# A change to a kernel

A Trainium2 kernel in raw Bass. Each change is traced through the code before it is run; then its result is given, and at the end why.

## The inputs

From the reference program:

~~~python
kernel_name = 'mk_seq_postln_d1_jaxref_r4_40f791'
~~~

The reference program's inputs, by name, type and shape:

~~~text
L0_attn_hidden_states: float32 [16, 512, 256]
L0_attn_Wq: float32 [256, 256]
L0_attn_bq: float32 [256]
L0_attn_Wk: float32 [256, 256]
L0_attn_bk: float32 [256]
L0_attn_Wv: float32 [256, 256]
L0_attn_bv: float32 [256]
L0_attn_Wo: float32 [256, 256]
L0_attn_bo: float32 [256]
L0_ffn_w_gate: float32 [704, 256]
L0_ffn_w_up: float32 [704, 256]
L0_ffn_w_down: float32 [256, 704]
~~~

## The kernel

This version passes the check below.

~~~python
from contextlib import ExitStack
import concourse.bass as bass
from concourse import mybir
F32 = mybir.dt.float32
F32R = mybir.dt.float32r
BF16 = mybir.dt.bfloat16
U8 = mybir.dt.uint8
U32 = mybir.dt.uint32
I32 = mybir.dt.int32
ALU = mybir.AluOpType
ACT = mybir.ActivationFunctionType
AX_X = mybir.AxisListType.X
P = 128
T = 4
HD = 16
BLK = 16
FEPS = 1e-6
LN_EPS = 1e-5
TINY = 1e-12
SHY = 1.0 + 2.0 ** -22
NEWTON = 3
BOWL = (4.0 / 3.0) ** 0.5
STEP = 8.0
FLOOR = 84.0
LN_OPS = 4 + 3 * NEWTON
LN_SLOTS = {2: (1, 5), 3: (0, 3, 6), 4: (0, 2, 4, 6), 7: (0, 1, 2, 3, 4, 5, 6)}
LN_A = ((0, 32, 2), (32, 16, 2), (48, 16, 4))
LN_B = ((0, 32, 2), (32, 16, 2), (48, 8, 4), (56, 4, 7), (60, 4, 7))
def need(eng, sem, count):
    if not (isinstance(count, int) and count <= 0):
        eng.wait_ge(sem, count)
def layer_kernel(nc, x_tok, x_feat, Wq, bq, Wk, bk, Wv, bv, Wo, bo, w_ffn, I, out):
    D, TOK = x_feat.shape
    NT = TOK // P
    NS = NT // T
    KC = D // P
    HB = P // HD
    NH = D // HD
    NW = w_ffn.shape[0]
    IC = NW // 3
    IP = IC * P
    DC = IC // KC
    HALF = I // 2
    NB = I // BLK
    XB = D // BLK
    with ExitStack() as ctx:
        def sb(name, shape, dt=F32):
            return ctx.enter_context(nc.sbuf_tensor(name, shape, dt))
        def sem(name):
            return ctx.enter_context(nc.semaphore(name))
        res = sb("res", [P, NT * D])
        row_sum, row_sq = (sb(f"row_{k}", [P, 2 * NT]) for k in ("sum", "sq"))
        dump = sb("dump", [P, D])
        rstd = sb("rstd", [P, NT])
        nbias = sb("nbias", [P, NT])
        ln_v = sb("ln_v", [P, 8 * T])
        ln_h = sb("ln_h", [P, 8 * T], U32)
        ln_t = sb("ln_t", [P, 8 * T])
        ln_u = sb("ln_u", [P, 8 * T])
        ident = sb("ident", [P, P])
        mask = sb("mask", [P, KC, P])
        qkv_hi = sb("qkv_hi", [P, KC, 3 * D], F32R)
        qkv_lo = sb("qkv_lo", [P, KC, 3 * D], F32R)
        bias_b = sb("bias_b", [P, 2 * D])
        bias_r = sb("bias_r", [P, D], F32R)
        ones_r = sb("ones_r", [P, P], F32R)
        wo = sb("wo", [P, KC, D])
        bo_b = sb("bo_b", [P, D])
        wf_hi = sb("wf_hi", [P, KC, NW * P], F32R)
        wf_lo = sb("wf_lo", [P, KC, NW * P], F32R)
        SCRATCH = 15616
        scratch = sb("scratch", [P, SCRATCH])
        taken = [0]
        rounded = sb("rounded", [P, 20 * KC * P], F32R)
        taken_r = [0]
        def cube_r(a, b):
            at = taken_r[0]
            taken_r[0] = at + a * b
            return rounded[:, at:at + a * b].rearrange("p (a b) -> p a b", a=a)
        def part(words, dt=F32):
            at = taken[0]
            taken[0] = at + words
            assert taken[0] <= SCRATCH
            view = scratch[:, at:at + words]
            return view if dt == F32 else view.bitcast(dt)
        def cube(a, b):
            return part(a * b).rearrange("p (a b) -> p a b", a=a)
        w_qkv = part(KC * 3 * D).rearrange("p (c n) -> p c n", c=KC)
        xt_raw = [cube(KC, P) for _ in range(T)]
        bias_f = scratch[:, taken[0]:taken[0] + D]
        feat = [part(2 * D) for _ in range(2)]
        prob = [part(2 * NH * (HD + 1)).rearrange("p (h e) -> p h e", e=HD + 1) for _ in range(2)]
        v_sb = [part(D) for _ in range(2)]
        hmax, hsum, hrec = ([part(2 * NH) for _ in range(2)] for _ in range(3))
        kv_m = cube(KC, P)
        until_post = taken[0]
        x_in = [part(D) for _ in range(T)]
        until_x_in = taken[0]
        x_bo = [part(D) for _ in range(T)]
        until_x_bo = taken[0]
        xt_hi = [cube_r(KC, P) for _ in range(T)]
        xt_lo = [cube_r(KC, P) for _ in range(T)]
        qt_hi = [cube_r(KC, P) for _ in range(T)]
        qt_lo = [cube_r(KC, P) for _ in range(T)]
        c_hi = cube_r(KC, D)
        c_lo = cube_r(KC, D)
        w_raw = part(D)
        w_xn = part(D)
        w_y = part(D // 4, U8)
        w_mg, w_c, w_g = (part(D // 2, BF16) for _ in range(3))
        w_q = part(D)
        w_mx, w_sc, w_s2, w_inv = (part(XB) for _ in range(4))
        e_xn = [part(2 * D) for _ in range(2)]
        e_y = [part(D // 2, U8) for _ in range(2)]
        e_mg, e_c, e_g = ([part(D, BF16) for _ in range(2)] for _ in range(3))
        e_mx, e_inv = ([part(2 * XB) for _ in range(2)] for _ in range(2))
        e_s2 = [part(2 * XB) for _ in range(3)]
        xq = part(T * D)
        hc = [part(I // 2, BF16) for _ in range(2)]
        hq = [part(IP) for _ in range(2)]
        taken[0] = taken_r[0] = 0
        xqt_hi = [cube_r(KC, P) for _ in range(2)]
        xqt_lo = [cube_r(KC, P) for _ in range(2)]
        hqt_hi = [cube_r(IC, P) for _ in range(2)]
        hqt_lo = [cube_r(IC, P) for _ in range(2)]
        assert taken_r[0] <= 16 * KC * P
        gated = [part(HALF) for _ in range(2)]
        hid, hxn = ([part(I) for _ in range(2)] for _ in range(2))
        hy = [part(I // 4, U8) for _ in range(2)]
        hmg = [part(I // 2, BF16) for _ in range(2)]
        bmx, binv = ([part(NB) for _ in range(2)] for _ in range(2))
        bs2 = [part(11 * (NB // 11 + 1)).rearrange("p (a b) -> p a b", a=11)[:, :, 0:NB // 11] for _ in range(2)]
        assert taken[0] <= until_post
        taken[0] = until_post
        o_t = [part(D) for _ in range(T)]
        assert taken[0] <= until_x_in
        taken[0] = until_x_in
        hg = [part(I // 2, BF16) for _ in range(2)]
        assert taken[0] <= until_x_bo
        bank = [ctx.enter_context(nc.psum_tensor(f"bank{k}", [P, 512], F32)) for k in range(6)]
        wide = ctx.enter_context(nc.psum_tensor("wide", [P, 1024], F32))
        pqk, pv = bank[0:2], bank[2]
        pqt, pkv = bank[3:5], bank[5]
        pc, po = wide[:, 0:512], wide[:, 512:1024]
        pg, pu = [bank[0], bank[2]], [bank[1], bank[3]]
        pxt, pd = bank[4], bank[5]
        ld_qkv, ld_bias, ld_wo, st_out = [sem(f"ld_qkv{k}") for k in range(3)], [sem("ld_bqk"), sem("ld_bv")], sem("ld_wo"), [sem(f"st_out{k}") for k in range(T)]
        ld_w = sem("ld_w")
        ld_xt = [sem(f"ld_xt{k}") for k in range(T)]
        ld_x = [sem(f"ld_x{k}") for k in range(T)]
        consts = sem("consts")
        wq_hi_s, wq_lo_s, bias_s, opened = sem("wq_hi_s"), sem("wq_lo_s"), sem("bias_s"), sem("opened")
        w_max, w_s2s, w_invs, w_scs, w_xns, w_ys, w_mgs, w_cs, w_gs, w_qs, w_t, w_his, w_los = (
            sem(f"w_{k}") for k in "max s2 inv sc xn y mg c g q t hi lo".split())
        a_xhi, a_xlo, a_xbo, a_seed, a_qk, a_qkv, a_max, a_sub, a_exp, a_v, a_sum, a_rec, a_feat = (
            sem(f"a_{k}") for k in "xhi xlo xbo seed qk qkv max sub exp v sum rec feat".split())
        a_post, a_qhi, a_qlo, a_kvm, a_c, a_chi, a_clo, a_out, a_res, a_sq, a_ln, a_x1 = (
            sem(f"a_{k}") for k in "post qhi qlo kvm c chi clo out res sq ln x1".split())
        e_max, e_s2s, e_invs, e_xns, e_ys, e_mgs, e_cs, e_gs, x_q = (
            sem(f"e_{k}") for k in "max s2 inv xn y mg c g q".split())
        x_t, x_hi, x_lo = sem("x_t"), sem("x_hi"), sem("x_lo")
        gu_a, gu_b, si_a, si_b, h_a, h_b, h_max, h_s2, h_inv, h_xn, h_y, h_mg, h_c, h_g, h_q = (
            sem(f"b_{k}") for k in
            "gua gub sia sib ha hb hmax hs2 hinv hxn hy hmg hc hg hq".split())
        h_t, h_hi, h_lo, d_s, y_s, y_sq, y_ln, y_o = (
            sem(f"b_{k}") for k in "ht hhi hlo d y ysq yln yo".split())
        block = ctx.enter_context(nc.Block())
        A_FROM, A_LOOP, A_TO = -1, (4, NS - 1), NS + 7
        B_FROM, B_LOOP, B_TO = -2, (6, NS - 2), NS + 3
        JOIN = NS + 1
        A_LN, B_LN = 8, 6
        def ready(m, batches, lag):
            starts = [first + count + lag + -(-LN_OPS // pace) for first, count, pace in batches]
            spans = [later - start for start, later in zip(starts, starts[1:])] + [batches[-1][1]]
            return [(g, first + k) for g, (first, count, _) in enumerate(batches) for k in range(count)
                    if starts[g] + k * spans[g] // count == m]
        def ln_ops(k, m, batches, lag):
            for g, (first, count, pace) in enumerate(batches):
                slots = LN_SLOTS[pace]
                if k in slots:
                    at = slots.index(k) + pace * (m - first - count - lag)
                    if 0 <= at < LN_OPS:
                        yield at, g
        def live(i, t, ahead=0):
            return not isinstance(i, int) or 0 <= T * i + t + ahead < NT
        def live_seq(i, ahead=0, count=NS):
            return not isinstance(i, int) or 0 <= i + ahead < count
        def pair(i, t, ahead):
            return 2 * i + (t + ahead) // 2, (t + ahead) // 2 % 2
        def run(eng, attention, ffn):
            for i in range(A_FROM, A_LOOP[0]):
                attention(i)
            for i in range(*A_LOOP):
                attention(i)
            for i in range(A_LOOP[1], A_TO):
                for t in range(T):
                    attention(i, [t])
                    if i - JOIN >= B_FROM:
                        ffn(i - JOIN, [t])
            for i in range(A_TO - JOIN, B_LOOP[0]):
                ffn(i)
            for i in range(*B_LOOP):
                ffn(i)
            for i in range(B_LOOP[1], B_TO):
                ffn(i)
        def w_bank(i):
            return pkv if isinstance(i, int) and i > NS else pc
        def rows(m):
            return bass.ds(m * D, D)
        def heads(ap):
            return ap.rearrange("p (h d) -> p h d", d=HD)
        def blocks(ap):
            return ap.rearrange("p (b e) -> p b e", e=BLK)
        def over(ap, n, e=BLK):
            return ap.unsqueeze(2).broadcast_to((P, n, e))
        @block.sync
        def _(sp):
            def weights(k, w):
                sp.dma_start(w_qkv[:, :, k * D:(k + 1) * D],
                             w.rearrange("(c p) n -> p c n", p=P)).then_inc(ld_qkv[k], 16)
            def bias(k, b):
                sp.dma_start(bias_b[:, k * D:(k + 1) * D],
                             b.rearrange("(a n) -> a n", a=1).broadcast_to((P, D))).then_inc(ld_bias[0], 16)
            def loads(i, steps=range(T)):
                for t in steps:
                    m = T * i + t
                    if live(i, t):
                        need(sp, a_xhi, m - T + 1)
                        need(sp, a_xlo, m - T + 1)
                        sp.dma_start(xt_raw[t],
                                     x_feat.rearrange("(c p) n -> p c n", p=P)[:, :, bass.ds(m * P, P)]
                                     ).then_inc(ld_xt[t], 16)
                    if live(i, t, -6):
                        s = (t - 6) % T
                        need(sp, a_xbo, m - 6 - T + 1)
                        sp.dma_start(x_in[s], x_tok[bass.ds((m - 6) * P, P), :]).then_inc(ld_x[s], 16)
            loads(0, [0])
            weights(0, Wq)
            weights(1, Wk)
            bias(0, bq)
            bias(1, bk)
            weights(2, Wv)
            loads(0, [1])
            sp.dma_start(bias_f[0:33:32, :], bv.rearrange("(a n) -> a n", a=1).broadcast_to((2, D))
                         ).then_inc(ld_bias[1], 16)
            loads(0, [2])
            sp.dma_start(w_raw, w_ffn[0, :, :]).then_inc(ld_w, 16)
            loads(0, [3])
            sp.dma_start(wo[:, :, :], Wo.rearrange("(c p) n -> p c n", p=P)).then_inc(ld_wo, 16)
            sp.dma_start(bo_b[:, :], bo.rearrange("(a n) -> a n", a=1).broadcast_to((P, D))).then_inc(ld_wo, 16)
            for i in range(1, A_LOOP[0]):
                loads(i)
            for i in range(*A_LOOP):
                loads(i)
            for i in range(A_LOOP[1], NS + 2):
                loads(i)
            def stores(i):
                for t in range(T):
                    m = T * i + t
                    sp.wait_ge(y_o, m + 1)
                    sp.dma_start(out[bass.ds(m * P, P), :], o_t[t]).then_inc(st_out[t], 16)
            for i in range(0, NS):
                stores(i)
            for t in range(T):
                sp.wait_ge(st_out[t], 16 * NS)
        @block.gpsimd
        def _(pool):
            pool.memset(ident[:, :], 0.0).then_inc(consts, 1)
            pool.memset(mask[:, :, :], 1.0 / (1.0 + FEPS)).then_inc(consts, 1)
            pool.wait_ge(consts, 1)
            pool.affine_select(out=ident[:, :], in_=ident[:, :], compare_op=ALU.not_equal, fill=1.0,
                               base=0, pattern=[[-1, P]], channel_multiplier=1).then_inc(consts, 1)
            band = mask[:, :, :].rearrange("p c (h d) -> p c h d", d=HD)
            pool.wait_ge(consts, 2)
            pool.affine_select(out=band, in_=band, compare_op=ALU.is_ge, fill=0.0, base=0,
                               pattern=[[0, KC], [-HD, HB], [0, HD]], channel_multiplier=1).then_inc(consts, 1)
            pool.wait_ge(consts, 4)
            pool.affine_select(out=band, in_=band, compare_op=ALU.is_ge, fill=0.0, base=HD - 1,
                               pattern=[[0, KC], [HD, HB], [0, HD]], channel_multiplier=-1).then_inc(consts, 1)
            for b in range(2):
                pool.memset(prob[b][:, 0:NH, HD:], FEPS * FEPS / (1.0 + FEPS))
                pool.memset(prob[b][:, NH:, HD:], FEPS)
            pool.memset(bias_r[:, :].bitcast(F32), 0.0)
            pool.memset(ones_r[:, :].bitcast(F32), 0.0).then_inc(consts, 1)
            pool.wait_ge(consts, 6)
            pool.memset(ones_r[0:1, :].bitcast(F32), 1.0)
            pool.memset(ones_r[32:33, :].bitcast(F32), 1.0).then_inc(consts, 1)
            pool.wait_ge(consts, 7)
            pool.memset(hq[0][:, I:IP], 0.0)
            pool.memset(hq[1][:, I:IP], 0.0).then_inc(consts, 1)
            def attention(i, steps=range(T)):
                for t in steps:
                    m = T * i + t
                    if live(i, t, -2):
                        b = t % 2
                        need(pool, a_rec, m - 1)
                        need(pool, a_post, m - 3)
                        pool.tensor_tensor(heads(feat[b]), prob[b][:, :, 0:HD], over(hrec[b], 2 * NH, HD),
                                           ALU.mult).then_inc(a_feat, 1)
                    if live(i, t, 2):
                        s = (t + 2) % T
                        need(pool, a_xhi, m + 3)
                        need(pool, a_qkv, m + 2 - T + 1)
                        pool.tensor_tensor(xt_lo[s], xt_raw[s], xt_hi[s].bitcast(F32),
                                           ALU.subtract).then_inc(a_xlo, 1)
                    if live(i, t, -6):
                        s = (t - 6) % T
                        if isinstance(i, int) and i < A_LOOP[0]:
                            pool.wait_ge(ld_wo, 32)
                        need(pool, ld_x[s], 16 * (i - 1 if t >= 2 else i - 2) + 16)
                        need(pool, a_res, m - 6 - T + 1)
                        pool.tensor_tensor(x_bo[s], x_in[s], bo_b[:, :], ALU.add).then_inc(a_xbo, 1)
                    if t == 2 and live_seq(i, 0, NW):
                        need(pool, w_mgs, i + 1)
                        need(pool, w_gs, i)
                        pool.tensor_tensor(w_c, w_xn, w_mg, ALU.add).then_inc(w_cs, 1)
                    if t == 0 and live_seq(i, 0, NW):
                        need(pool, w_invs, i + 1)
                        need(pool, w_cs, i)
                        need(pool, w_ys, i)
                        pool.tensor_tensor(blocks(w_xn), blocks(w_raw), over(w_inv, XB), ALU.mult).then_inc(w_xns, 1)
                    if t == 3 and live_seq(i, 0, NW):
                        need(pool, w_t, i)
                        need(pool, w_scs, i + 1)
                        need(pool, w_gs, i + 1)
                        pool.tensor_tensor(blocks(w_q), blocks(w_g), over(w_sc, XB), ALU.mult).then_inc(w_qs, 1)
            def ffn(i, steps=range(T)):
                for t in steps:
                    m = T * i + t
                    b, b1 = t % 2, (t + 1) % 2
                    if isinstance(i, int) and (i, t) == (0, 0):
                        pool.wait_ge(a_feat, NT)
                        pool.wait_ge(a_post, NT)
                        pool.wait_ge(a_c, NS)
                    if live(i, t, -2):
                        need(pool, h_xn, m - 1)
                        need(pool, h_g, m - 3)
                        need(pool, h_mg, m - 1)
                        pool.tensor_tensor(hc[b], hxn[b], hmg[b], ALU.add).then_inc(h_c, 1)
                    if live(i, t, 2):
                        s = (t + 2) % T
                        p, e = pair(i, t, 2)
                        half = slice(t % 2 * D, (t % 2 + 1) * D)
                        scales = slice(t % 2 * XB, (t % 2 + 1) * XB)
                        need(pool, e_gs, p + 1)
                        need(pool, x_t, m + 2 - T + 1)
                        pool.tensor_tensor(blocks(xq[:, s * D:(s + 1) * D]), blocks(e_g[e][:, half]),
                                           over(e_s2[p % 3][:, scales], XB), ALU.mult).then_inc(x_q, 1)
                    if live(i, t, -1):
                        need(pool, h_q, m - 2)
                        need(pool, h_c, m - 2)
                        need(pool, h_y, m - 2)
                        need(pool, h_inv, m)
                        pool.tensor_tensor(blocks(hxn[b1]), blocks(hid[b1]), over(binv[b1], NB),
                                           ALU.mult).then_inc(h_xn, 1)
                    if live(i, t, -2):
                        need(pool, h_t, m - 3)
                        need(pool, h_g, m - 1)
                        pool.tensor_tensor(hq[b][:, 0:I].rearrange("p (a c e) -> p a c e", a=11, e=BLK),
                                           hg[b].rearrange("p (a c e) -> p a c e", a=11, e=BLK),
                                           bs2[b].unsqueeze(3).broadcast_to((P, 11, NB // 11, BLK)),
                                           ALU.mult).then_inc(h_q, 1)
                    if t % 2 == 0 and live(i, t, 6):
                        p, e = pair(i, t, 6)
                        need(pool, e_max, p + 1)
                        need(pool, e_invs, p - 2)
                        need(pool, x_q, 2 * (p - 2))
                        pool.tensor_scalar(e_s2[p % 3], e_mx[e], SHY / 6.0, TINY * SHY, ALU.mult, ALU.max).then_inc(e_s2s, 1)
                    if t % 2 and live(i, t, 5):
                        p, e = pair(i, t, 5)
                        need(pool, e_invs, p + 1)
                        need(pool, e_cs, p - 1)
                        need(pool, e_ys, p - 1)
                        pool.tensor_tensor(blocks(e_xn[e]), blocks(res[:, bass.ds(p * 2 * D, 2 * D)]),
                                           over(e_inv[e], 2 * XB), ALU.mult).then_inc(e_xns, 1)
            run(pool, attention, ffn)
        @block.scalar
        def _(act):
            def weights_hi(k):
                cols = slice(k * D, (k + 1) * D)
                act.wait_ge(ld_qkv[k], 16)
                act.activation(qkv_hi[:, :, cols], w_qkv[:, :, cols], ACT.Copy).then_inc(wq_hi_s, 1)
            def x_hi_step(n):
                s = n % T
                need(act, ld_xt[s], 16 * (n // T) + 16)
                need(act, a_qkv, n - T + 1)
                act.activation(xt_hi[s], xt_raw[s], ACT.Copy).then_inc(a_xhi, 1)
            def seed(n):
                act.activation(pqk[n % 2][:, :], bias_b[:, 0:2 * D], ACT.Copy).then_inc(a_seed, 1)
            x_hi_step(0)
            weights_hi(0)
            weights_hi(1)
            act.wait_ge(ld_bias[0], 32)
            act.wait_ge(opened, 1)
            seed(0)
            weights_hi(2)
            act.wait_ge(opened, 2)
            seed(1)
            x_hi_step(1)
            def squares(n, norm, added, sq):
                at = bass.ds(n + norm * NT, 1)
                if norm == 1 and n == 0:
                    act.wait_ge(a_sq, NT)
                need(act, sq, n)
                need(act, added, n + 1)
                act.activation(dump[:, :], res[:, rows(n)], ACT.Square, bias=row_sum[:, at], scale=-1.0 * D,
                               accum_out=row_sq[:, at]).then_inc(sq, 1)
            def normalise(n, dst, ln, count, done):
                need(act, ln, count)
                act.activation(dst, res[:, rows(n)], ACT.Identity, bias=nbias[:, bass.ds(n, 1)],
                               scale=rstd[:, bass.ds(n, 1)]).then_inc(done, 1)
            def attention(i, steps=range(T)):
                for t in steps:
                    m = T * i + t
                    b1 = (t - 1) % 2
                    def q_hi():
                        s = (t - 3) % T
                        need(act, a_post, m - 2)
                        need(act, a_out, m - 3 - T + 1)
                        act.activation(qt_hi[s], pqt[b1][:, 0:KC * P].rearrange("p (c n) -> p c n", c=KC),
                                       ACT.Copy).then_inc(a_qhi, 1)
                    if live(i, t, -1):
                        need(act, a_qkv, m)
                        need(act, a_post, m - 2)
                        act.activation(v_sb[b1], pv[:, 0:D], ACT.Copy).then_inc(a_v, 1)
                    if t == 1 and live_seq(i, 0, NW):
                        need(act, w_mgs, i)
                        need(act, w_xns, i + 1)
                        act.activation(w_y, w_xn, ACT.Square, scale=BOWL).then_inc(w_ys, 1)
                        need(act, w_cs, i)
                        need(act, w_gs, i)
                        need(act, w_ys, i + 1)
                        act.activation(w_mg, w_y, ACT.Copy, bias=FLOOR, scale=STEP).then_inc(w_mgs, 1)
                    if t == 1 and live_seq(i, 0, NW) and live_seq(i, 1, NW):
                        need(act, w_max, i + 1)
                        need(act, w_xns, i + 1)
                        act.dma_start(w_raw, w_ffn.rearrange("j p n -> (j p) n")[bass.ds((i + 1) * P, P), :]
                                      ).then_inc(ld_w, 16)
                    if t < 3 and live(i, t, -3):
                        q_hi()
                    if live(i, t, -1):
                        need(act, a_sub, m)
                        act.activation(prob[b1][:, :, 0:HD], prob[b1][:, :, 0:HD], ACT.Exp).then_inc(a_exp, 1)
                    if m >= 1 and live(i, t, 1):
                        need(act, a_sub, m)
                        seed(m + 1)
                    if t == 3 and live(i, t, -3):
                        q_hi()
                    if m + 2 >= 2 and live(i, t, 2):
                        x_hi_step(m + 2)
                    if t == 2 and live_seq(i, -1):
                        need(act, a_c, i)
                        need(act, a_out, T * (i - 1))
                        act.activation(c_hi[:, :, :], pc.rearrange("p (c n) -> p c n", c=KC),
                                       ACT.Copy).then_inc(a_chi, 1)
                    if t == 0 and live_seq(i, -1, NW):
                        need(act, w_t, i)
                        act.activation(wf_hi[:, :, bass.ds((i - 1) * P, P)],
                                       w_bank(i)[:, 0:D].rearrange("p (c n) -> p c n", c=KC), ACT.Copy).then_inc(w_his, 1)
                    if live(i, t, -8):
                        squares(m - 8, 0, a_res, a_sq)
                    for g, n in ready(m, LN_A, A_LN):
                        normalise(n, res[:, rows(n)], a_ln, LN_OPS * (g + 1), a_x1)
            def ffn(i, steps=range(T)):
                for t in steps:
                    m = T * i + t
                    b, b1 = t % 2, (t + 1) % 2
                    if isinstance(i, int) and (i, t) == (-1, 3):
                        act.wait_ge(a_qkv, NT)
                        act.wait_ge(a_xlo, NT)
                    if isinstance(i, int) and (i, t) == (0, 0):
                        act.wait_ge(a_feat, NT)
                        act.wait_ge(a_post, NT)
                        act.wait_ge(a_c, NS)
                    if isinstance(i, int) and (i, t) == (0, 3):
                        act.wait_ge(a_out, NT)
                        act.wait_ge(a_qlo, NT)
                    if live(i, t, -1):
                        need(act, gu_b, m)
                        need(act, h_b, m - 1)
                        act.activation(gated[1], pg[1][:, 0:HALF], ACT.Silu).then_inc(si_b, 1)
                    if t % 2 == 0 and live(i, t, 4):
                        p, e = pair(i, t, 4)
                        need(act, e_xns, p + 1)
                        need(act, e_mgs, p - 1)
                        act.activation(e_y[e], e_xn[e], ACT.Square, scale=BOWL).then_inc(e_ys, 1)
                    if live(i, t, -6):
                        squares(m - 6, 1, y_s, y_sq)
                    for g, n in ready(m, LN_B, B_LN):
                        need(act, st_out[n % T], 16 * (n // T))
                        normalise(n, o_t[n % T], y_ln, LN_OPS * (g + 1), y_o)
                    if live(i, t):
                        need(act, gu_a, m + 1)
                        need(act, h_a, m)
                        act.activation(gated[0], pg[0][:, 0:HALF], ACT.Silu).then_inc(si_a, 1)
                    if live(i, t, -3):
                        need(act, h_t, m - 2)
                        need(act, d_s, m - 4)
                        act.activation(hqt_hi[b1][:, :, :], wide[:, 0:IP].rearrange("p (c n) -> p c n", c=IC),
                                       ACT.Copy).then_inc(h_hi, 1)
                    if live(i, t, 1):
                        need(act, x_t, m + 2)
                        need(act, gu_b, m)
                        act.activation(xqt_hi[b1][:, :, :], pxt[:, 0:KC * P].rearrange("p (c n) -> p c n", c=KC),
                                       ACT.Copy).then_inc(x_hi, 1)
                    if t % 2 == 0 and live(i, t, 4):
                        p, e = pair(i, t, 4)
                        need(act, e_ys, p + 1)
                        need(act, e_cs, p - 1)
                        need(act, e_gs, p - 1)
                        act.activation(e_mg[e], e_y[e], ACT.Copy, bias=FLOOR, scale=STEP).then_inc(e_mgs, 1)
                    if live(i, t, -1):
                        need(act, h_xn, m)
                        need(act, h_mg, m - 2)
                        act.activation(hy[b1], hxn[b1], ACT.Square, scale=BOWL).then_inc(h_y, 1)
                    if live(i, t, -1):
                        need(act, h_y, m)
                        need(act, h_c, m - 2)
                        need(act, h_g, m - 2)
                        act.activation(hmg[b1], hy[b1], ACT.Copy, bias=FLOOR, scale=STEP).then_inc(h_mg, 1)
            run(act, attention, ffn)
        @block.vector
        def _(dve):
            for k in range(3):
                cols = slice(k * D, (k + 1) * D)
                dve.wait_ge(wq_hi_s, k + 1)
                dve.tensor_tensor(qkv_lo[:, :, cols], w_qkv[:, :, cols], qkv_hi[:, :, cols].bitcast(F32),
                                  ALU.subtract).then_inc(wq_lo_s, 1)
            dve.wait_ge(consts, 6)
            dve.wait_ge(ld_bias[1], 16)
            dve.tensor_copy(bias_r[0:1, :], bias_f[0:1, :]).then_inc(bias_s, 1)
            dve.tensor_copy(bias_r[32:33, :], bias_f[32:33, :]).then_inc(bias_s, 1)
            dve.wait_ge(bias_s, 2)
            dve.tensor_tensor(bias_r[32:33, :], bias_f[32:33, :], bias_r[32:33, :].bitcast(F32),
                              ALU.subtract).then_inc(bias_s, 1)
            def layer_norm(k, g, batches, norm, done, sq):
                n, count, _ = batches[g]
                at = slice(n, n + count)
                stat = slice(n + norm * NT, n + count + norm * NT)
                v, h, t_, u = (x[:, 0:count] for x in (ln_v, ln_h, ln_t, ln_u))
                y = rstd[:, at]
                if k == 0:
                    if norm == 1:
                        dve.wait_ge(a_x1, n + count)
                    dve.wait_ge(sq, n + count)
                    op = dve.tensor_scalar(v, row_sq[:, stat], 1.0 / D ** 3, LN_EPS, ALU.mult, ALU.add)
                else:
                    dve.wait_ge(done, g * LN_OPS + k)
                    if k == 1:
                        op = dve.tensor_scalar(h, v.bitcast(U32), 1, None, ALU.logical_shift_right)
                    elif k == 2:
                        op = dve.tensor_scalar(y.bitcast(I32), h, -1.0, float(0x5F3759DF), ALU.mult, ALU.add)
                    elif k == LN_OPS - 1:
                        op = dve.scalar_tensor_tensor(nbias[:, at], row_sum[:, stat], -1.0 / D, y, ALU.mult, ALU.mult)
                    elif k % 3 == 0:
                        op = dve.scalar_tensor_tensor(t_, y, -0.5, y, ALU.mult, ALU.mult)
                    elif k % 3 == 1:
                        op = dve.tensor_tensor(u, t_, v, ALU.mult)
                    else:
                        op = dve.scalar_tensor_tensor(y, u, 1.5, y, ALU.add, ALU.mult)
                op.then_inc(done, 1)
            def attention(i, steps=range(T)):
                for t in steps:
                    m = T * i + t
                    b, b1 = t % 2, (t - 1) % 2
                    def ln(k):
                        for at, g in ln_ops(k, m, LN_A, A_LN):
                            layer_norm(at, g, LN_A, 0, a_ln, a_sq)
                    def q_lo():
                        s = (t - 3) % T
                        need(dve, a_qhi, m - 2)
                        need(dve, a_out, m - 3 - T + 1)
                        dve.tensor_tensor(qt_lo[s], pqt[b1][:, 0:KC * P].rearrange("p (c n) -> p c n", c=KC),
                                          qt_hi[s].bitcast(F32), ALU.subtract).then_inc(a_qlo, 1)
                    def residual():
                        need(dve, a_xbo, m - 6)
                        need(dve, a_out, m - 6)
                        dve.scalar_tensor_tensor(res[:, rows(m - 7)], po[:, 0:D], 1.0, x_bo[(t - 7) % T], ALU.mult, ALU.add,
                                                 accum_out=row_sum[:, m - 7:m - 6]).then_inc(a_res, 1)
                    if t < 3 and live(i, t, -3):
                        q_lo()
                    if t < 3 and live(i, t, -7):
                        residual()
                    ln(0)
                    if t == 3 and live_seq(i, 1, NW):
                        need(dve, ld_w, 16 * (i + 2))
                        need(dve, w_scs, i + 1)
                        need(dve, w_s2s, i + 1)
                        dve.tensor_reduce(w_mx, blocks(w_raw), axis=AX_X, op=ALU.max,
                                          apply_absolute_value=True).then_inc(w_max, 1)
                    if t == 3 and live_seq(i, 0, NW):
                        need(dve, w_cs, i + 1)
                        need(dve, w_qs, i)
                        dve.tensor_tensor(w_g, w_c, w_mg, ALU.subtract).then_inc(w_gs, 1)
                    if live(i, t):
                        need(dve, a_qk, m + 1)
                        need(dve, a_sub, m - 1)
                        dve.tensor_reduce(hmax[b], heads(pqk[b][:, :]), axis=AX_X, op=ALU.max).then_inc(a_max, 1)
                    ln(1)
                    if t == 3 and live_seq(i, 1, NW):
                        need(dve, w_max, i + 2)
                        need(dve, w_invs, i + 1)
                        dve.tensor_scalar(w_s2, w_mx, SHY / 6.0, TINY * SHY, ALU.mult, ALU.max).then_inc(w_s2s, 1)
                    if t == 0 and live_seq(i, 0, NW):
                        need(dve, w_max, i + 1)
                        need(dve, w_qs, i)
                        dve.tensor_scalar(w_sc, w_mx, 1.0 / (6.0 * SHY), TINY / SHY, ALU.mult, ALU.max).then_inc(w_scs, 1)
                    if live(i, t, -1):
                        if (i, t) == (0, 1):
                            dve.wait_ge(consts, 6)
                        need(dve, a_exp, m)
                        need(dve, a_rec, m - 2)
                        dve.tensor_reduce(hsum[b1], prob[b1], axis=AX_X, op=ALU.add).then_inc(a_sum, 1)
                    if t == 3 and live(i, t, -7):
                        residual()
                    if t == 3 and live(i, t, -3):
                        q_lo()
                    ln(2)
                    ln(3)
                    if live(i, t):
                        need(dve, a_max, m + 1)
                        need(dve, a_feat, m - 1)
                        dve.tensor_tensor(prob[b][:, :, 0:HD], heads(pqk[b][:, :]), over(hmax[b], 2 * NH, HD),
                                          ALU.subtract).then_inc(a_sub, 1)
                    ln(4)
                    if live(i, t, -1):
                        need(dve, a_sum, m)
                        need(dve, a_feat, m - 2)
                        dve.reciprocal(hrec[b1], hsum[b1]).then_inc(a_rec, 1)
                    if t == 1 and live_seq(i, -1):
                        need(dve, a_post, T * i)
                        need(dve, a_c, i - 1)
                        dve.tensor_tensor(kv_m, pkv[:, 0:KC * P].rearrange("p (c n) -> p c n", c=KC),
                                          mask[:, :, :], ALU.mult).then_inc(a_kvm, 1)
                    ln(5)
                    if t == 3 and live_seq(i, 1, NW):
                        need(dve, w_s2s, i + 2)
                        need(dve, w_xns, i + 1)
                        dve.reciprocal(w_inv, w_s2).then_inc(w_invs, 1)
                    if t == 0 and live_seq(i, -1, NW):
                        need(dve, w_his, i)
                        dve.tensor_tensor(wf_lo[:, :, bass.ds((i - 1) * P, P)],
                                          w_bank(i)[:, 0:D].rearrange("p (c n) -> p c n", c=KC),
                                          wf_hi[:, :, bass.ds((i - 1) * P, P)].bitcast(F32),
                                          ALU.subtract).then_inc(w_los, 1)
                    if t == 2 and live_seq(i, -1):
                        need(dve, a_chi, i)
                        need(dve, a_out, T * (i - 1))
                        dve.tensor_tensor(c_lo[:, :, :], pc.rearrange("p (c n) -> p c n", c=KC),
                                          c_hi[:, :, :].bitcast(F32), ALU.subtract).then_inc(a_clo, 1)
                    ln(6)
            def ffn(i, steps=range(T)):
                for t in steps:
                    m = T * i + t
                    b, b1 = t % 2, (t + 1) % 2
                    if isinstance(i, int) and (i, t) == (-1, 3):
                        dve.wait_ge(a_qkv, NT)
                        dve.wait_ge(a_xlo, NT)
                    if isinstance(i, int) and (i, t) == (0, 0):
                        dve.wait_ge(a_feat, NT)
                        dve.wait_ge(a_post, NT)
                        dve.wait_ge(a_c, NS)
                    if isinstance(i, int) and (i, t) == (0, 3):
                        dve.wait_ge(a_out, NT)
                    if isinstance(i, int) and (i, t) == (0, 2):
                        dve.wait_ge(a_res, NT)
                    even, odd = t % 2 == 0, t % 2 == 1
                    def ln(k):
                        for at, g in ln_ops(k, m, LN_B, B_LN):
                            layer_norm(at, g, LN_B, 1, y_ln, y_sq)
                    if even and live(i, t, 6):
                        p, e = pair(i, t, 6)
                        if isinstance(i, int):
                            dve.wait_ge(a_x1, 2 * p + 2)
                        need(dve, e_s2s, p - 1)
                        dve.tensor_reduce(e_mx[e], blocks(res[:, bass.ds(p * 2 * D, 2 * D)]), axis=AX_X,
                                          op=ALU.max, apply_absolute_value=True).then_inc(e_max, 1)
                    if live(i, t, -1):
                        need(dve, si_b, m)
                        need(dve, h_xn, m - 2)
                        dve.tensor_tensor(hid[b1][:, HALF:I], gated[1], pu[1][:, 0:HALF], ALU.mult).then_inc(h_b, 1)
                    ln(0)
                    if live(i, t, -5):
                        need(dve, d_s, m - 4)
                        dve.scalar_tensor_tensor(res[:, rows(m - 5)], pd[:, 0:D], 1.0, res[:, rows(m - 5)], ALU.mult, ALU.add,
                                                 accum_out=row_sum[:, NT + m - 5:NT + m - 4]).then_inc(y_s, 1)
                    if live(i, t, -1):
                        need(dve, h_b, m)
                        need(dve, h_s2, m - 2)
                        dve.tensor_reduce(bmx[b1][:, NB // 2:NB], blocks(hid[b1][:, HALF:I]), axis=AX_X, op=ALU.max,
                                          apply_absolute_value=True).then_inc(h_max, 1)
                    ln(1)
                    if odd and live(i, t, 5):
                        p, e = pair(i, t, 5)
                        need(dve, e_s2s, p + 1)
                        need(dve, e_xns, p - 1)
                        dve.reciprocal(e_inv[e], e_s2[p % 3]).then_inc(e_invs, 1)
                    if odd and live(i, t, 3):
                        p, e = pair(i, t, 3)
                        need(dve, e_mgs, p + 1)
                        need(dve, e_gs, p - 1)
                        dve.tensor_tensor(e_c[e], e_xn[e], e_mg[e], ALU.add).then_inc(e_cs, 1)
                    if live(i, t, -1):
                        need(dve, h_max, 2 * m)
                        need(dve, h_inv, m - 2)
                        need(dve, h_q, m - 2)
                        dve.tensor_scalar(bs2[b1], bmx[b1], SHY / 6.0, TINY * SHY, ALU.mult, ALU.max).then_inc(h_s2, 1)
                    ln(2)
                    if live(i, t, -1):
                        need(dve, h_s2, m)
                        need(dve, h_xn, m - 2)
                        dve.reciprocal(binv[b1], bs2[b1]).then_inc(h_inv, 1)
                    if live(i, t, -2):
                        need(dve, h_c, m - 1)
                        need(dve, h_q, m - 3)
                        dve.tensor_tensor(hg[b], hc[b], hmg[b], ALU.subtract).then_inc(h_g, 1)
                    ln(3)
                    if live(i, t):
                        need(dve, si_a, m + 1)
                        need(dve, h_xn, m - 1)
                        dve.tensor_tensor(hid[b][:, 0:HALF], gated[0], pu[0][:, 0:HALF], ALU.mult).then_inc(h_a, 1)
                    ln(4)
                    if live(i, t, -3):
                        need(dve, h_hi, m - 2)
                        need(dve, d_s, m - 4)
                        dve.tensor_tensor(hqt_lo[b1][:, :, :], wide[:, 0:IP].rearrange("p (c n) -> p c n", c=IC),
                                          hqt_hi[b1][:, :, :].bitcast(F32), ALU.subtract).then_inc(h_lo, 1)
                    if live(i, t):
                        need(dve, h_a, m + 1)
                        need(dve, h_s2, m - 1)
                        dve.tensor_reduce(bmx[b][:, 0:NB // 2], blocks(hid[b][:, 0:HALF]), axis=AX_X, op=ALU.max,
                                          apply_absolute_value=True).then_inc(h_max, 1)
                    ln(5)
                    if live(i, t, 1):
                        need(dve, x_hi, m + 2)
                        need(dve, gu_b, m)
                        dve.tensor_tensor(xqt_lo[b1][:, :, :], pxt[:, 0:KC * P].rearrange("p (c n) -> p c n", c=KC),
                                          xqt_hi[b1][:, :, :].bitcast(F32), ALU.subtract).then_inc(x_lo, 1)
                    ln(6)
                    if odd and live(i, t, 3):
                        p, e = pair(i, t, 3)
                        need(dve, e_cs, p + 1)
                        need(dve, x_q, 2 * (p - 1))
                        dve.tensor_tensor(e_g[e], e_c[e], e_mg[e], ALU.subtract).then_inc(e_gs, 1)
            run(dve, attention, ffn)
        @block.tensor
        def _(pe):
            def three(dst, x_hi_ap, x_lo_ap, w_hi_ap, w_lo_ap, chunks, first=True):
                terms = [(x, w, c) for c in range(chunks)
                         for x, w in ((x_hi_ap, w_hi_ap), (x_hi_ap, w_lo_ap), (x_lo_ap, w_hi_ap))]
                for n, (x, w, c) in enumerate(terms):
                    last = pe.matmul(dst, x(c), w(c), start=first and n == 0, stop=n == len(terms) - 1,
                                     skip_group_check=not first)
                return last
            pe.wait_ge(consts, 5)
            for b in range(2):
                for c in range(2):
                    last = pe.matmul(pqk[b][:, c * D:(c + 1) * D], ident[:, :], mask[:, :, :],
                                     start=c == 0, stop=True, skip_group_check=True)
                last.then_inc(opened, 1)
            pe.wait_ge(wq_lo_s, 2)
            def qkv(dst, t, lo, hi):
                return three(dst, lambda c: xt_hi[t][:, c, :], lambda c: xt_lo[t][:, c, :],
                             lambda c: qkv_hi[:, c, lo:hi], lambda c: qkv_lo[:, c, lo:hi], KC, first=False)
            def attention(i, steps=range(T)):
                for t in steps:
                    m = T * i + t
                    b = t % 2
                    def out_step():
                        s = (t - 7) % T
                        need(pe, a_qlo, m - 6)
                        need(pe, a_clo, i - 1 if t < 3 else i)
                        need(pe, a_res, m - 7)
                        three(po[:, 0:D], lambda c: qt_hi[s][:, c, :], lambda c: qt_lo[s][:, c, :],
                              lambda c: c_hi[:, c, :], lambda c: c_lo[:, c, :], KC).then_inc(a_out, 1)
                    if t < 3 and live(i, t, -7):
                        out_step()
                    if live(i, t):
                        need(pe, a_xlo, m + 1)
                        need(pe, a_seed, m + 1)
                        qkv(pqk[b][:, :], t, 0, 2 * D).then_inc(a_qk, 1)
                    if t == 3 and live(i, t, -7):
                        out_step()
                    if t == 0 and live_seq(i, -1, NW):
                        need(pe, w_qs, i)
                        need(pe, a_clo, min(i - 2, NS) if isinstance(i, int) else i - 2)
                        for c in range(KC):
                            last = pe.transpose(w_bank(i)[:, c * P:(c + 1) * P], w_q[:, c * P:(c + 1) * P], ident[:, :])
                        last.then_inc(w_t, 1)
                    if live(i, t):
                        if isinstance(i, int) and (i, t) == (0, 0):
                            pe.wait_ge(wq_lo_s, 3)
                            pe.wait_ge(consts, 7)
                            pe.wait_ge(bias_s, 3)
                        need(pe, a_v, m)
                        pe.matmul(pv[:, 0:D], ones_r[:, :], bias_r[:, :], start=True, stop=False,
                                  skip_group_check=True)
                        qkv(pv[:, 0:D], t, 2 * D, 3 * D).then_inc(a_qkv, 1)
                    if t == 2 and live_seq(i, -1):
                        if isinstance(i, int) and i < A_LOOP[0]:
                            pe.wait_ge(ld_wo, 32)
                        need(pe, a_kvm, i)
                        need(pe, w_los, min(i, NW) if isinstance(i, int) else i)
                        for c in range(KC):
                            last = pe.matmul(pc[:, c * D:(c + 1) * D], kv_m[:, c, :], wo[:, c, :],
                                             start=True, stop=True)
                        last.then_inc(a_c, 1)
                    if live(i, t, -2):
                        s = (t - 2) % T
                        need(pe, a_feat, m - 1)
                        need(pe, a_v, m - 1)
                        need(pe, a_qlo, m - 3)
                        if s == 0:
                            need(pe, a_kvm, i)
                        for c in range(KC):
                            pe.transpose(pqt[b][:, c * P:(c + 1) * P], feat[b][:, c * P:(c + 1) * P], ident[:, :])
                        for c in range(KC):
                            last = pe.matmul(pkv[:, c * P:(c + 1) * P], v_sb[b][:, c * P:(c + 1) * P],
                                             feat[b][:, D + c * P:D + (c + 1) * P],
                                             start=s == 0 and c == 0, stop=s == T - 1, skip_group_check=True)
                        last.then_inc(a_post, 1)
            def gate_up(h, b):
                for dst, at in ((pg[h], 0), (pu[h], IP)):
                    cols = slice(at + h * HALF, at + (h + 1) * HALF)
                    last = three(dst[:, 0:HALF], lambda c: xqt_hi[b][:, c, :], lambda c: xqt_lo[b][:, c, :],
                                 lambda c: wf_hi[:, c, cols], lambda c: wf_lo[:, c, cols], KC)
                return last
            def down(w):
                return lambda k: w[:, k // DC, 2 * IP + (k % DC) * D:2 * IP + (k % DC + 1) * D]
            def ffn(i, steps=range(T)):
                for t in steps:
                    m = T * i + t
                    b, b1 = t % 2, (t + 1) % 2
                    if isinstance(i, int) and (i, t) == (-1, 3):
                        pe.wait_ge(a_qlo, NT)
                    if isinstance(i, int) and (i, t) == (0, 0):
                        pe.wait_ge(a_sub, NT)
                        pe.wait_ge(a_v, NT)
                        pe.wait_ge(w_los, 2 * IC)
                    if isinstance(i, int) and (i, t) == (0, 3):
                        pe.wait_ge(a_res, NT)
                        pe.wait_ge(a_clo, NS)
                        pe.wait_ge(w_los, NS)
                        pe.wait_ge(consts, 8)
                    if isinstance(i, int) and (i, t) == (1, 0):
                        pe.wait_ge(w_los, NW)
                    if live(i, t):
                        need(pe, x_lo, m + 1)
                        need(pe, h_a, m)
                        gate_up(0, b).then_inc(gu_a, 1)
                    if live(i, t, -3):
                        need(pe, h_q, m - 2)
                        need(pe, h_lo, m - 3)
                        for c in range(IC):
                            last = pe.transpose(wide[:, c * P:(c + 1) * P], hq[b1][:, c * P:(c + 1) * P], ident[:, :])
                        last.then_inc(h_t, 1)
                    if live(i, t, 1):
                        s = (t + 1) % T
                        need(pe, x_q, m + 2)
                        need(pe, x_lo, m + 1)
                        for c in range(KC):
                            last = pe.transpose(pxt[:, c * P:(c + 1) * P],
                                                xq[:, s * D + c * P:s * D + (c + 1) * P], ident[:, :])
                        last.then_inc(x_t, 1)
                    if live(i, t, -4):
                        need(pe, h_lo, m - 3)
                        need(pe, y_s, m - 4)
                        three(pd[:, 0:D], lambda c: hqt_hi[b][:, c, :], lambda c: hqt_lo[b][:, c, :],
                              down(wf_hi), down(wf_lo), IC).then_inc(d_s, 1)
                    if live(i, t):
                        need(pe, h_b, m)
                        gate_up(1, b).then_inc(gu_b, 1)
            run(pe, attention, ffn)
_ATTN = [f"L0_attn_{n}" for n in ("Wq", "bq", "Wk", "bk", "Wv", "bv", "Wo", "bo")]
def ffn_pieces(np, gate, up, down):
    hidden, width = gate.shape
    chunks = -(-hidden // P)
    pad = np.zeros((chunks * P - hidden, width), gate.dtype)
    padded = np.concatenate([down, np.zeros((width, chunks * P - hidden), down.dtype)], axis=1)
    by_half = padded.reshape(width // P, P, 2, chunks // 2, P).transpose(3, 0, 1, 2, 4)
    rows = np.concatenate([gate, pad, up, pad, by_half.reshape(chunks * P, width)])
    return np.ascontiguousarray(rows.reshape(3 * chunks, P, width))
def kernel(**inputs):
    import numpy as np
    import concourse.bacc as bacc
    from concourse.bass_utils import run_bass_kernel_spmd
    x = np.asarray(inputs["L0_attn_hidden_states"])
    tokens = x.reshape(-1, x.shape[-1])
    arrays = {"x_tok": np.ascontiguousarray(tokens), "x_feat": np.ascontiguousarray(tokens.T)}
    for name in _ATTN:
        arrays[name] = np.ascontiguousarray(inputs[name])
    gate, up, down = (np.asarray(inputs[f"L0_ffn_w_{n}"]) for n in ("gate", "up", "down"))
    arrays["w_ffn"] = ffn_pieces(np, gate, up, down)
    nc = bacc.Bacc("TRN2", target_bir_lowering=False, num_devices=1)
    args = [nc.dram_tensor(n, a.shape, mybir.dt.from_np(a.dtype), kind="ExternalInput").ap()
            for n, a in arrays.items()]
    out = nc.dram_tensor("out", tokens.shape, F32, kind="ExternalOutput").ap()
    layer_kernel(nc, *args, gate.shape[0], out)
    r = run_bass_kernel_spmd(nc, [arrays], core_ids=[0])
    return r.results[0]["out"].reshape(x.shape)
~~~

## The check

Each version is built for the chip and then run in the instruction-level simulator with its race detector on. The run must end, and the outputs must be finite and agree with the reference within bounds. A version can fail by a data race, a semaphore race, a deadlock, NaN or inf, wrong values, a read of memory that it has not written, or a refusal by the build. The simulator fills memory that was never written with NaN and refuses most reads of bytes that still belong to an earlier tile.

## Change 1, to the kernel above

~~~diff
--- before.py
+++ after.py
@@ -17,6 +17,7 @@
 FEPS = 1e-6
 LN_EPS = 1e-5
 TINY = 1e-12
+KVW = 64
 SHY = 1.0 + 2.0 ** -22
 NEWTON = 3
 BOWL = (4.0 / 3.0) ** 0.5
@@ -630,8 +631,12 @@
                     if t == 1 and live_seq(i, -1):
                         need(dve, a_post, T * i)
                         need(dve, a_c, i - 1)
-                        dve.tensor_tensor(kv_m, pkv[:, 0:KC * P].rearrange("p (c n) -> p c n", c=KC),
-                                          mask[:, :, :], ALU.mult).then_inc(a_kvm, 1)
+                        for k in range(0, P, KVW):
+                            at = slice(k, k + KVW)
+                            op = dve.tensor_tensor(kv_m[at, :, at],
+                                                   pkv[at, 0:KC * KVW].rearrange("p (c n) -> p c n", c=KC),
+                                                   mask[at, :, at], ALU.mult)
+                        op.then_inc(a_kvm, 1)
                     ln(5)
                     if t == 3 and live_seq(i, 1, NW):
                         need(dve, w_s2s, i + 2)
@@ -815,9 +820,11 @@
                         for c in range(KC):
                             pe.transpose(pqt[b][:, c * P:(c + 1) * P], feat[b][:, c * P:(c + 1) * P], ident[:, :])
                         for c in range(KC):
-                            last = pe.matmul(pkv[:, c * P:(c + 1) * P], v_sb[b][:, c * P:(c + 1) * P],
-                                             feat[b][:, D + c * P:D + (c + 1) * P],
-                                             start=s == 0 and c == 0, stop=s == T - 1, skip_group_check=True)
+                            for k in range(0, P, KVW):
+                                at = slice(c * P + k, c * P + k + KVW)
+                                last = pe.matmul(pkv[k:k + KVW, c * KVW:(c + 1) * KVW], v_sb[b][:, at],
+                                                 feat[b][:, D + at.start:D + at.stop], start=s == 0 and c == 0,
+                                                 stop=s == T - 1, skip_group_check=True, tile_position=(0, k))
                         last.then_inc(a_post, 1)
             def gate_up(h, b):
                 for dst, at in ((pg[h], 0), (pu[h], IP)):
~~~

### Trace

1. The diff, hunk by hunk.
- Hunk 1 adds the constant `KVW = 64`.
- Hunk 2 (vector, `t == 1`) replaces one full masked multiply from `pkv` into `kv_m` by two multiplies on 64-partition diagonal blocks. They read `pkv[at, 0:KC * KVW]` and `mask[at, :, at]` and write `kv_m[at, :, at]`. `a_kvm` is incremented after the second.
- Hunk 3 (tensor, post step) replaces each 128x128 matmul into `pkv` by two with 64x64 outputs, at partitions 0 and 64, with `tile_position=(0, k)`. `a_post` still increments on the last matmul.

2. Sizes. `bias_b[:, 0:2 * D]` is copied onto a `[P, 512]` bank, so D = 256, KC = 2, NH = 16, HB = 8. `LN_A` runs to token tile 64, so NT = 64 and NS = 16. Each head spans 16 columns, so 64 columns hold four whole heads.

3. Are the new matmuls legal? The stationary operand is `v_sb[b][:, at]`, [128, 64]. The moving operand is `feat[b][:, D + at.start:D + at.stop]`, [128, 64]. With c = 1, k = 64, `at` is 192:256 and the moving slice is 448:512, inside the 512 words of `feat`. The output is `pkv[64:128, 64:128]`, 64 partitions by 64 fp32 columns in one bank. Both inputs start at partition 0 and the output at partition 0 or 64. The Trainium skill's TensorE page requires the tile position to match those starts, and (0, 0) and (0, 64) do. Two column tiles of one row tile may share a bank on disjoint partitions, so no collision arises between the pair.

4. Does the accumulation survive the split? At s = 0, c = 0, k = 0, `start` is true on quadrants 0 and 1, which clears the bank's bits there and overwrites columns 0:64. With k = 64 it is true on quadrants 2 and 3 and does the same there. At c = 1 `start` is false; columns 64:128 have clear bits in all four quadrants, so both matmuls overwrite. For s = 1, 2, 3 every bit is set and all four matmuls add. The PSUM page gives the zero region as bank by written quadrants, so the k = 64 start leaves the k = 0 partial sums alone. This part is sound.

5. Does the reader find the blocks where they were put? For k = 0 the vector engine takes `pkv[0:64, 0:128]` as (c, n) with n = 64, so column c*64 + n, the same as the writer's `c * KVW`. For k = 64 it takes partitions 64:128 of those columns. Element (64 + p, c*64 + n) is V column c*128 + 64 + p against feature column c*128 + 64 + n, and it lands in `kv_m[64 + p, c, 64 + n]`. The placement is right. Shapes agree at [64, 2, 64] for all three operands.

6. Vector operand rules: one input is PSUM and one is SBUF, with 64 starting partitions equal to 0 or 64 on both. There are not two SBUF inputs, so the quadrant hazard does not apply. `mask` is complete long before: `pe.wait_ge(consts, 5)` and the matmuls on `mask` precede everything that leads to `a_post`.

7. Does the single increment cover both multiplies? The VectorE queue is strict FIFO, and the two write disjoint partitions with no read between them. An instruction's output flushes before the next, held one finishes. The second changes start quadrant from 0 to 2, so by the Vector page's held rule it starts only once the first has finished. Its increment therefore covers the first. `a_kvm` still goes up by one per sequence: 1 after i = 1, 16 after i = 16, as `need(pe, a_kvm, i)` expects.

8. Are the reuse orders kept? The next sequence's first `pkv` write at s == 0 waits `need(pe, a_kvm, i)`; the overwriting of `kv_m` waits `need(dve, a_c, i - 1)`. Both lines stand unchanged and cover both halves.

9. Names: `at` and `op` are locals of the vector `attention`; `ln` binds its own `at` in its own loop, and `at` in `layer_norm` is separate. On the tensor side `last` comes from the last of four matmuls, which finish in program order. No capture goes wrong.

10. Who writes all the bytes of `kv_m` that are read? The consumer is `pe.matmul(pc[:, c * D:(c + 1) * D], kv_m[:, c, :], wo[:, c, :], start=True, stop=True)`, which loads the full [128, 128] block. The vector engine now writes rows 0:64 at columns 0:64 and rows 64:128 at columns 64:128. Rows 0:64 at columns 64:128 and rows 64:128 at columns 0:64 are no longer written. Previously the full multiply by `mask` put zeros there. Does anything else fill them?

11. Addresses in `scratch`, in words: `w_qkv` 0:1536, `xt_raw` 1536:2560, `feat` 2560:3584, `prob` 3584:4672, `v_sb` 4672:5184, `hmax`, `hsum`, `hrec` 5184:5376, `kv_m` 5376:5632. `bias_f` is at 2560:2816, within `feat`. `x_in` begins at 5632. No attention buffer overlaps 5376:5632. The pool's memsets go to `ident`, `mask`, the last column of `prob`, `bias_r`, `ones_r` and the tail of `hq`. The second layout, reset with `taken[0] = 0`, may cover the range with `hid`, `hxn` and the like, but those writers run in `ffn`.

12. When is the first read? With t == 2 and i = 1, after `need(pe, a_kvm, 1)`. The ffn steps begin only at i - JOIN = -2, i = 15. The only early write near there is the `hq` tail memset. `hq` comes after the `w_` and `e_` buffers and `xq` in the first layout, well above 5632. So at i = 1 both off-diagonal blocks, for c = 0 and c = 1, hold bytes never written.

13. Effect: pc[m, n] is the sum over p of kv_m[p, c, m] * wo[p, c, n]. For m < 64 it includes p = 64..127 from an unwritten block, and for m >= 64 it includes p = 0..63 from the other. Every element of `pc` takes in the NaN fill, which would pass through `c_hi`, `c_lo`, `po` and `res` to the output. No wait or schedule avoids this.

14. Weighing: the split matmuls, compact bank layout, increments and waits all hold. The certain fault is the full-width stationary read of `kv_m` whose off-diagonal 64x64 blocks have no writer, met in sequence 0's context matmul at i = 1. The forecast is a failure as a read of never-written memory; the NaN that follows is its consequence and the nearest alternative label.

Verdict before the run: it reads memory that it has not written, or goes out of bounds (chance of passing: 3 in 100).

### Result

The version read memory that it had not written, or went out of bounds.

~~~text
RuntimeError: Attempt to read data for sbuf tensor scratch (id: 27) accessed memory that's partially uninitialized
~~~

## Trying a fix

Step 10 found this fault, and steps 11 to 13 place it: the message's `scratch` holds `kv_m` at words 5376:5632, and "partially uninitialized" fits a [128, 128] stationary read whose two off-diagonal 64x64 blocks have no writer. A repair must supply those zeros once, before the first context matmul.

~~~diff
--- before.py
+++ after.py
@@ -282,4 +282,5 @@
                 pool.memset(prob[b][:, 0:NH, HD:], FEPS * FEPS / (1.0 + FEPS))
                 pool.memset(prob[b][:, NH:, HD:], FEPS)
+            pool.memset(kv_m, 0.0)
             pool.memset(bias_r[:, :].bitcast(F32), 0.0)
             pool.memset(ones_r[:, :].bitcast(F32), 0.0).then_inc(consts, 1)
~~~

The memset precedes the sixth `consts` increment, which the vector engine awaits before any `kv_m` write and the tensor engine passes with its wait for 7. Later writes touch only the diagonal blocks, and the second layout's attention-range buffers end below word 5376, so the zeros last all 16 sequences. No count or space changes. The remaining risk is the single `a_kvm` increment over two multiplies, or a PSUM rule on the split accumulation hidden by the first stop. Chance of passing: 88 in 100.

The patched version passed the check.

The pass confirms that the unwritten off-diagonal blocks were the fault and that no second one stops the check; the patched version was not run on a chip. The memset cures the fault by supplying the missing zeros. It adds no wait or increment, and both halves of the change stay, so it gives up nothing of it. The try says that a repair must supply the zeros. That is too strict, because narrowing the context matmul so that it reads only the written blocks of `kv_m` would also remove the unwritten read; this was not tried.

## Why change 1 failed

The rule is the check's own: a version fails by a read of memory that it has not written. The wait on `a_kvm` counts a finished multiply and does not show that the whole block is covered. Before the change, the full multiply by `mask` stored the zeros along with the diagonal. A chip would be harmed too: by the code, leftover SBUF contents would be multiplied into every element of `pc` (not run).

The trace in hindsight. The forecast was right. Step 10 decided it by comparing the written blocks with the full-width read, and steps 11 and 12 excluded another writer. Step 11's remark that the second layout may cover the range with `hid` and `hxn` does not hold: with an `I` of 704, which fits the 11-way split of the blocks and the six chunks of `IC`, the buffers placed from word 0 end at word 4862, below `kv_m`. Step 13's spread of NaN to the output was not run, because the simulator refused the read first. The patched version keeps the split matmuls and the two diagonal multiplies, so its pass agrees with steps 3 to 8 in the simulator. It does not settle column tiles sharing a bank on a chip, which rests on the Trainium skill's PSUM page; step 3 states that point without naming the page.

To carry over. When a full masked write is narrowed to its non-zero blocks, check that every consumer is narrowed as well or that something zeroes the remaining blocks before the first full-width read.
